# Transformer layer with rotary self-attention, cross-attention and top-two expert feed-forward

A Trainium2 kernel in raw Bass, and a series of changes to it. Each change is traced through the code, then its result is given.

One core runs projections, ALiBi self-attention, cross-attention, norms and a mixture of eight experts, with each engine's program written by hand and the engines ordered against one another only by semaphores. The prep stage splits query and key values into three bf16 parts: the vector engine fills QF and RF, the scalar engine copies them into parts, and the sync engine stores them to DRAM. Attention walks 16 heads with a three-slot operand ring, while two PSUM banks R carry the scores for the maxima, the shifts and the row sums between the tensor and vector engines through filled and freed counts. In the expert stage the tensor engine fills S banks, the scalar engine applies Gelu into the two halves of HID, second_layer accumulates into four banks OB, and the vector engine adds the gated results into AT. Initial credits on s_gelu, s_moe and s_moef stand for buffers that are free at the start.

## The inputs

The reference program's inputs, by name, type and shape:

~~~text
x: float32 [1, 2048, 256]
ctx_1024: float32 [1, 1601, 256]
mask_Bx1x1xS2_bf1: bool [1, 1, 1, 1601]
L0_attn_qkv_w: float32 [768, 256]
L0_attn_proj_w: float32 [256, 256]
L0_attn_proj_b: float32 [256]
L0_attn_slopes: float32 [16]
L0_xattn_Wq: float32 [256, 256]
L0_xattn_Wk: float32 [256, 256]
L0_xattn_Wv: float32 [256, 256]
L0_xattn_Wo: float32 [256, 256]
L0_ffn_router_w: float32 [8, 256]
L0_ffn_w1: float32 [8, 1024, 256]
L0_ffn_b1: float32 [8, 1024]
L0_ffn_w2: float32 [8, 256, 1024]
L0_ffn_b2: float32 [8, 256]
~~~

## The kernel

This version passes the check below. Parts that the changes do not touch are left out, as marked.

~~~python
from contextlib import ExitStack
import concourse.bass as bass
from concourse import mybir
import numpy as np
ALU = mybir.AluOpType
ACT = mybir.ActivationFunctionType
AX = mybir.AxisListType
F32 = mybir.dt.float32
BF16 = mybir.dt.bfloat16
U8 = mybir.dt.uint8
P = 128
N = 2048
C = 256
CT = C // P
H = 16
D = C // H
NX = 1601
NXP = -(-NX // P) * P
TT = N // P
QB = 512
NQB = N // QB
E = 8
F = 1024
FT = F // P
PARTS = 3
PAIRS = 6
BIAS_ROWS = 12
MASK_ROW = 12
S0 = 13
A_ROWS = S0 + PAIRS * D
B_ROWS = A_ROWS + PARTS
RING = 3
PRING = 6
MASKED = -1.0e38
SCALE = float(D) ** -0.5
MAX_BIAS = 8.0
EPS = 1e-5
HEADS_LOOPED = 12
class Plan:
    def __init__(self, nk, keys):
        self.nk = nk
        self.keys = keys
        self.chunk = keys // 4
        self.nu = NQB * nk
        self.np = self.nu // 2
        self.nb = self.nu // 4
        self.max_slots = self.nb - (3 if nk == 16 else 2)
        self.last_batch = [((q + 1) * nk - 1) // 4 for q in range(NQB)]
# ... lines 49 to 62 left out
    def saves(self, b, first):
        out = []
        for q in range(NQB):
            at = self.last_batch[q] + 2
            if at == b:
                out.append((q, 0))
            if at - self.nb == b and not first:
                out.append((q, -1))
        return out
    def ring_before(self, h):
        return 4 * TT + 2 + (4 * TT + 2 + NQB) * h - (0 if isinstance(h, int) and h == 0 else 1)
PROLOGUE = [("max", n // 4, n % 4) for n in range(4 * TT)] + [("shift", 0, 0)]
SELF = Plan(TT, N)
CROSS = Plan(NXP // P, NXP)
def width(item):
    return 2 if item[0] == "shift" else 1
def layer(nc, x, xT, ctxT, mask, wqkvT, wrotT, wpT, bp, slopes, xwqT, xwkT, xwvT, xwoT, rT, w1T, b1T, w2T, b2,
          cosT, sinT, constQ, constQX, constKL, constK0, ones3, ident, identb, dist, distT, sel, pick, out):
    with ExitStack() as ctx:
        def sb(name, shape, dt=F32):
            return ctx.enter_context(nc.sbuf_tensor(name, shape, dt))
        def ps(name, shape, dt=F32):
            return ctx.enter_context(nc.psum_tensor(name, shape, dt))
        def sem(name):
            return ctx.enter_context(nc.semaphore(name))
        X = sb("X", [P, TT, C])
        AT = sb("AT", [P, TT, C])
        XT = sb("XT", [P, CT, N])
        arena = sb("arena", [P, (TT + NXP // P) * C + CT * NXP])
        VA = arena[:, 0:TT * C].rearrange("p (t c) -> p t c", c=C)
        VX = arena[:, TT * C:(TT + NXP // P) * C].rearrange("p (t c) -> p t c", c=C)
        CX = arena[:, (TT + NXP // P) * C:].rearrange("p (k n) -> p k n", k=CT)
        HID = arena[:, 0:2 * FT * QB].rearrange("p (b f n) -> p b f n", b=2, f=FT)
        oper = sb("oper", [P, RING * 3 * N], BF16)
        QO = oper[:, 0:RING * N].rearrange("p (r n) -> p r n", r=RING)
        KO = oper[:, RING * N:].rearrange("p (r v n) -> p r v n", r=RING, v=2)
# ... lines 99 to 101 left out
        PT = sb("PT", [P, PRING, 2, QB])
# ... lines 103 to 105 left out
        OS = sb("OS", [P, 2, QB])
        VS = sb("VS", [P, RING, TT, 2 * D])
        SD = sb("SD", [P, RING, PARTS, P], BF16)
# ... lines 109 to 112 left out
        QF = flatPT[:, 2 * N:2 * N + 3 * QB].rearrange("p (b n) -> p b n", b=3)
        RF = flatAT[:, 6 * QB:8 * QB].rearrange("p (b n) -> p b n", b=2)
        parts = sb("parts", [P, 3, PARTS, QB], BF16)
        wqkv = sb("wqkv", [P, CT, 3 * C])
        wrot = sb("wrot", [P, CT, 2 * C])
        wp = sb("wp", [P, CT, C])
        xwq = sb("xwq", [P, CT, C])
        xwk = sb("xwk", [P, CT, C])
        xwv = sb("xwv", [P, CT, C])
        xwo = sb("xwo", [P, CT, C])
        bpS = sb("bpS", [P, C])
        b2S = sb("b2S", [E, C])
        b1S = sb("b1S", [P, E * FT])
        b1E = sb("b1E", [P, 2, FT])
        rS = sb("rS", [P, CT, E])
        idf = sb("idf", [P, P])
        idb = sb("idb", [P, P], BF16)
        dS = sb("dS", [P, P], BF16)
        dTS = sb("dTS", [P, P], BF16)
        selS = sb("selS", [P, D + 1])
        slB = sb("slB", [P, H])
        sl8 = sb("sl8", [P, H])
        slP = sb("slP", [P, PARTS, H], BF16)
        slPF = sb("slPF", [P, PARTS, H])
        slR = sb("slR", [P, H])
        slopeDiag = sb("slopeDiag", [P, 2, PARTS, P], BF16)
        slRow = sb("slRow", [6 * H, 8])
        slRowB = sb("slRowB", [6 * H, 4], BF16)
        mU8 = sb("mU8", [1, NX], U8)
        mRow = sb("mRow", [1, NXP], BF16)
        CM = sb("CM", [P, TT, 4])
        NM = sb("NM", [P, TT])
        NR = sb("NR", [P, TT])
        SH = sb("SH", [P, PARTS, TT], BF16)
        MT = sb("MT", [PARTS * TT, P], BF16)
        RC = sb("RC", [P, 2, 4, 1])
        ATT = sb("ATT", [P, 2, CT, P])
        stats = sb("stats", [P, 2, 6])
        agg = sb("agg", [P, 2, 2])
        var = sb("var", [P, 2, 5])
        L = sb("L", [P, TT, E])
        G = sb("G", [P, TT, E])
        rank = sb("rank", [P, TT, E])
        cmp_ = sb("cmp_", [P, TT, E])
        beat = sb("beat", [P, TT, E])
        top = sb("top", [P, TT, 1])
        pickS = sb("pickS", [6 * H, PARTS])
        GT = PT[0:E, 0:2, :, :].rearrange("p a b c -> p (a b c)")
        S = [ps(f"S{i}", [P, 2, QB]) for i in range(2)]
        O = [ps(f"O{i}", [P, QB]) for i in range(2)]
        R = [ps(f"R{i}", [P, QB]) for i in range(2)]
        qD = nc.dram_tensor("qD", [PARTS, C, N], BF16).ap()
        kD = nc.dram_tensor("kD", [PARTS, C, N], BF16).ap()
        qxD = nc.dram_tensor("qxD", [PARTS, C, N], BF16).ap()
        kxD = nc.dram_tensor("kxD", [PARTS, C, NXP], BF16).ap()
        slD = nc.dram_tensor("slD", [6 * H, N], BF16).ap()
        sdD = nc.dram_tensor("sdD", [H * P, PARTS * P], BF16).ap()
# ... lines 170 to 234 left out
        SA, XA = Att("self"), Att("cross")
        block = ctx.enter_context(nc.Block())
        def items_of(kind, n):
            return [(kind, half, c * n, n) for half in range(CT) for c in range(4)]
# ... lines 239 to 241 left out
        NPREP = len(PREP1)
        def head_steps(engine, body):
            body(0, 0, 0)
            with engine.Fori(0, HEADS_LOOPED // RING) as it:
                for c in range(RING):
                    h = it * RING + (1 + c)
                    body(h, (1 + c) % RING, it + (1 + c) // RING)
            for h in range(HEADS_LOOPED + 1, H):
                body(h, h % RING, h // RING)
        @block.sync
        def _(sp):
            sp.dma_start(XT[:, :, :], xT.rearrange("(k p) n -> p k n", p=P)).then_inc(s_x, 16)
            sp.dma_start(wqkv[:, :, :], wqkvT.rearrange("(k p) n -> p k n", p=P)).then_inc(s_w, 16)
            sp.dma_start(wrot[:, :, :], wrotT.rearrange("(k p) n -> p k n", p=P)).then_inc(s_w, 16)
            sp.dma_start(cosS, cosT).then_inc(s_rope, 16)
            sp.dma_start(sinS, sinT).then_inc(s_rope, 16)
            sp.dma_start(CX[:, :, 0:NX], ctxT.rearrange("(k p) n -> p k n", p=P)).then_inc(s_c, 16)
            for w, src in ((xwk, xwkT), (xwv, xwvT), (xwq, xwqT), (wp, wpT), (xwo, xwoT)):
# ... lines 260 to 262 left out
            sp.dma_start(b2S[:, :], b2).then_inc(s_m, 16)
            sp.dma_start(b1S[:, :], b1T).then_inc(s_m, 16)
            sp.dma_start(rS[:, :, :], rT.rearrange("(k p) n -> p k n", p=P)).then_inc(s_m, 16)
            for r in range(RING):
                sp.dma_start(QO[0:S0, r, :], constQ).then_inc(s_const, 16)
                sp.dma_start(KO[0:S0, r, 0, :], constKL).then_inc(s_const, 16)
                sp.dma_start(KO[0:S0, r, 1, :], constK0).then_inc(s_const, 16)
                for v in range(2):
                    sp.dma_start(KO[A_ROWS:B_ROWS, r, v, :], ones3).then_inc(s_const, 16)
            def store_parts(items, first):
                for n, (kind, half, c0, w) in enumerate(items):
                    i = first + n
                    sp.wait_ge(s_lo, i + 1)
                    sp.dma_start(dest[kind][:, half * P:(half + 1) * P, c0:c0 + w].rearrange("s r c -> r s c"),
                                 parts[:, i % 3, :, 0:w]).then_inc(s_st[i % 3], 16)
# ... lines 278 to 289 left out
            def attention_loads(A, plan, qsrc, ksrc):
                alibi = A is SA
                def load(h, c):
# ... lines 293 to 298 left out
                    for v in range(2 if alibi else 1):
                        k = KO[S0:A_ROWS, c, v, 0:plan.keys]
                        row = 0
                        for part, times in ((0, 3), (1, 2), (2, 1)):
                            sp.dma_start(k[row:row + times * D, :],
                                         ksrc[part:part + 1, rows, :].to_broadcast([times, D, plan.keys])).then_inc(ld, 16)
                            row += times * D
                    if alibi:
                        srows = bass.ds(h * 6, 6)
                        sp.dma_start(QO[0:BIAS_ROWS:2, c, :], slD[srows, :]).then_inc(ld, 16)
                        sp.dma_start(KO[1:BIAS_ROWS:2, c, 0, :], slD[srows, :]).then_inc(ld, 16)
                        sp.dma_start(SD[:, c, :, :].rearrange("p s j -> p (s j)"), sdD[bass.ds(h * P, P), :]).then_inc(ld, 16)
                def place_shift(h, c):
                    sp.wait_ge(A.freed, plan.ring_before(h))
                    for s in range(PARTS):
                        sp.dma_start(QO[A_ROWS + s:A_ROWS + s + 1, c, :],
                                     MT[s * TT:(s + 1) * TT, :]).then_inc(A.shift_loaded, 16)
# ... lines 316 to 318 left out
                def step(h, c, turn):
                    whole = isinstance(h, int)
                    if not (whole and (h == 0 or h + 2 >= H)):
                        sp.wait_ge(A.scores, plan.np * h)
                        load(h + 2, (c + 2) % RING)
                    if not (whole and h + 1 >= H):
                        place_shift(h + 1, (c + 1) % RING)
# ... lines 326 to 328 left out
            for r in range(RING):
                sp.dma_start(QO[0:S0, r, :], constQX).then_inc(s_mrow, 16)
                sp.dma_start(KO[0:BIAS_ROWS, r, 0, :], constK0[0:BIAS_ROWS, :]).then_inc(s_mrow, 16)
                if r == 0:
                    sp.wait_ge(s_mask, 2)
# ... lines 334 to 338 left out
            def load_w1(e, b):
                sp.dma_start(W1[:, b, :, :], w1T[bass.ds(e * C, C), :].rearrange("(k p) f -> p k f", p=P)).then_inc(s_w1[b], 16)
            def load_w2(e, b):
                sp.dma_start(W2[:, b, :, :], w2T[bass.ds(e * F, F), :].rearrange("(f p) c -> p f c", p=P)).then_inc(s_w2[b], 16)
            sp.wait_ge(XA.scores, CROSS.np * H)
            for e in range(2):
                load_w1(e, e)
                load_w2(e, e)
            with sp.Fori(0, E // 2 - 1) as it:
                for b in range(2):
                    e = it * 2 + b
                    sp.wait_ge(s_hid, e * (4 * FT) + 4 * FT)
                    load_w1(e + 2, b)
                    sp.wait_ge(s_moe, e * TT + TT + 4)
                    load_w2(e + 2, b)
            for t in range(TT):
                sp.wait_ge(s_xn, 2 * TT + t + 1)
                sp.dma_start(out[t * P:(t + 1) * P, :], X[:, t, :]).then_inc(s_out, 16)
            sp.wait_ge(s_out, 16 * TT)
        @block.gpsimd
        def _(pool):
            pool.dma_start(slB[:, :], slopes.partition_broadcast(P)).then_inc(s_k, 16)
            pool.dma_start(slRow[:, 0:1],
                           slopes.rearrange("(h s o) -> h s o", s=1, o=1).to_broadcast([H, 6, 1])).then_inc(s_k, 16)
            pool.dma_start(mU8[:, :], mask).then_inc(s_k, 16)
            for dst, src in ((idf, ident), (idb, identb), (dS, dist), (dTS, distT), (selS, sel), (pickS, pick)):
                pool.dma_start(dst[:, :], src).then_inc(s_k, 16)
            pool.memset(CX[:, :, NX:NXP], 0.0).then_inc(s_zero, 1)
# ... lines 367 to 369 left out
            def stage(A, plan, V):
                nk = plan.nk
                def step(h, c, turn):
                    if not (isinstance(h, int) and h < RING):
                        pool.wait_ge(A.pv, plan.nb * (h - RING + 1))
                    pool.tensor_copy(VS[:, c, 0:nk, 0:D], V[:, 0:nk, bass.ds(h * D, D)]).then_inc(A.v, 1)
                step(0, 0, 0)
                step(1, 1, 0)
# ... lines 378 to 389 left out
        def _(pe):
# ... lines 391 to 405 left out
            def v_proj(src, wt, off, n, first):
                for t in range(n):
                    i = first + t
                    if i >= 2:
                        pe.wait_ge(s_vs, i - 1)
                    for k in range(CT):
                        mm = pe.matmul(R[i % 2][:, 0:C], src[:, k, t * P:(t + 1) * P], wt[:, k, off:off + C],
                                       start=(k == 0), stop=(k == CT - 1))
                    mm.then_inc(s_v, 1)
# ... lines 415 to 422 left out
            def attention(A, plan):
                alibi = A is SA
                nk, ch = plan.nk, plan.chunk
                def ring_item(item, pos, bank, h, c):
                    kind, a, b = item
                    if kind == "shift":
                        pe.wait_ge(A.freed, pos)
                    elif not isinstance(pos, int) or pos >= 2:
                        pe.wait_ge(A.freed, pos - 1)
                    slot = R[bank % 2]
                    if kind == "max":
# ... lines 434 to 461 left out
                def loads_due(h, c2):
                    per = 16 * (12 if alibi else 6)
                    if isinstance(h, int):
                        return per * ((h + 1) // RING + 1)
                    return turn_now[0] * per
# ... lines 467 to 486 left out
                def pv_batch(b, h, c):
                    pe.wait_ge(A.exps, plan.np * h + (2 * b + 2))
                    for u in range(4 * b, 4 * b + 4):
                        qb, kt = u // nk, u % nk
                        if kt == 0 and not (isinstance(h, int) and h == 0 and qb < 2):
                            pe.wait_ge(A.saved, h * NQB + (qb - 1))
                        g = kt % 4
                        mm = pe.matmul(O[qb % 2][32 * g:32 * g + 32, :], VS[:, c, kt, :],
                                       PT[:, (c * plan.np + u // 2) % PRING, u % 2, :],
                                       start=(kt < 4), stop=(kt + 4 >= nk), skip_group_check=True)
                    mm.then_inc(A.pv, 1)
                def step(h, c, turn):
                    whole = isinstance(h, int)
                    first, last = whole and h == 0, whole and h == H - 1
                    turn_now[0] = turn + (1 if c == RING - 1 else 0) + 1
                    pos = plan.ring_before(h)
                    static = plan.ring_before(0 if first else 1)
                    pe.wait_ge(A.shift_loaded, (h + 1) * 16 * PARTS)
                    off = 0
                    for b in range(plan.nb):
                        items = plan.ring_items(b, first, last)
                        cut = -(-len(items) // 2)
                        for half in range(2):
                            p = 2 * b + half
                            if not (first and p < 2):
                                pe.wait_ge(A.exps, plan.np * h + (p - 1))
                            scores_unit(2 * p, h, c)
                            scores_unit(2 * p + 1, h, c).then_inc(A.scores, 1)
                            for item in (items[:cut], items[cut:])[half]:
                                ring_item(item, pos + off, static + off, h, c)
                                off += width(item)
                        if b == 0:
                            if not first:
                                pv_batch(plan.nb - 1, h - 1, (c - 1) % RING)
                            pe.wait_ge(A.v, h + 1)
                        else:
                            pv_batch(b - 1, h, c)
# ... lines 524 to 534 left out
            def project_norm(call, A, plan, w):
                pe.wait_ge(A.freed, plan.ring_before(H) - (4 * TT + 2) + 1)
                b0 = call * TT
                for s in range(TT + 3):
# ... lines 539 to 581 left out
            for t in range(TT):
                mm = pe.transpose(S[t // 8][0:E, t // 4 % 2, (t % 4) * P:(t % 4 + 1) * P], G[:, t, :], idf[:, :])
            mm.then_inc(s_gt, 1)
            pe.wait_ge(s_gts, 4)
            for t in range(TT):
                if t >= 2:
                    pe.wait_ge(s_acc0, t - 1)
                pe.matmul(O[t % 2][:, 0:C], GT[:, t * P:(t + 1) * P], b2S[:, :], start=True, stop=True).then_inc(s_b2, 1)
            pe.wait_ge(s_acc0, TT)
            HB = [S[0][:, 0, :], S[0][:, 1, :], S[1][:, 0, :], S[1][:, 1, :]]
            OB = [O[0], O[1], R[0], R[1]]
            pe.sem_inc(s_gelu, 4)
            pe.sem_inc(s_moe, 4)
            pe.sem_inc(s_moef, 4)
            def first_layer(e, b, tb):
                for f in range(FT):
                    n = tb * FT + f
                    pe.wait_ge(s_gelu, e * (4 * FT) + n + 1)
                    for k in range(CT):
                        mm = pe.matmul(HB[f % 4], W1[:, b, k, f * P:(f + 1) * P], XT[:, k, tb * QB:(tb + 1) * QB],
                                       start=(k == 0), stop=(k == CT - 1))
                    mm.then_inc(s_hid, 1)
            def second_layer(e, b, tb):
                pe.wait_ge(s_gelu, e * (4 * FT) + (tb + 1) * FT + 4)
                for j in range(4):
                    pe.wait_ge(s_moef, e * TT + tb * 4 + j + 1)
                    for f in range(FT):
                        mm = pe.matmul(OB[j][:, 0:C], HID[:, tb % 2, f, j * P:(j + 1) * P], W2[:, b, f, :],
                                       start=(f == 0), stop=(f == FT - 1))
                    mm.then_inc(s_moe, 1)
            with pe.Fori(0, E // 2) as it:
                for b in range(2):
                    e = it * 2 + b
                    pe.wait_ge(s_w1[b], it * 16 + 16)
                    first_layer(e, b, 0)
                    pe.wait_ge(s_w2[b], it * 16 + 16)
                    for tb in range(1, 4):
                        first_layer(e, b, tb)
# ... lines 620 to 622 left out
        def _(act):
            def prep(items, first):
                n = len(items)
                for s in range(n + 1):
                    if s < n:
                        i, w = first + s, items[s][3]
                        act.wait_ge(s_q, i + 1)
                        if i >= 3:
                            act.wait_ge(s_st[i % 3], 16 * (i // 3))
                        act.activation(parts[:, i % 3, 0, 0:w], QF[:, i % 3, 0:w], ACT.Copy).then_inc(s_hi, 1)
                    if s >= 1:
                        i, w = first + s - 1, items[s - 1][3]
                        act.wait_ge(s_r, i + 1)
                        act.activation(parts[:, i % 3, 1, 0:w], RF[:, i % 2, 0:w], ACT.Copy).then_inc(s_mi, 1)
            def v_save(V, n, first):
                for t in range(n):
                    i = first + t
                    act.wait_ge(s_v, i + 1)
                    act.activation(V[:, t, :], R[i % 2][:, 0:C], ACT.Copy).then_inc(s_vs, 1)
            prep(PREP1[0:16], 0)
            v_save(VA, TT, 0)
            prep(PREP1[16:], 16)
            v_save(VX, NXP // P, TT)
            def attention(A, plan):
                def save(q, h):
                    act.wait_ge(A.pv, plan.nb * h + (plan.last_batch[q] + 1))
                    if not (isinstance(h, int) and h == 0 and q < 2):
                        act.wait_ge(A.sums, h * NQB + (q - 1))
                    act.activation(OS[:, q % 2, :], O[q % 2][:, :], ACT.Copy).then_inc(A.saved, 1)
                def step(h, c, turn):
                    first = isinstance(h, int) and h == 0
                    for b in range(plan.nb):
                        for p in (2 * b, 2 * b + 1):
                            act.wait_ge(A.scores, plan.np * h + (p + 1))
                            if not (first and p < PRING):
                                act.wait_ge(A.pv, plan.nb * h + (p // 2 - PRING // 2 + 1))
                            act.activation(PT[:, (c * plan.np + p) % PRING, :, :], S[(c * plan.np + p) % 2][:, :, :],
                                           ACT.Exp).then_inc(A.exps, 1)
                            if p % 2 == 0:
                                for q, back in plan.saves(b, first):
                                    save(q, h + back)
# ... lines 664 to 667 left out
            def root(i):
                act.wait_ge(s_var, i + 1)
                act.activation(var[:, i % 2, 1:2], var[:, i % 2, 0:1], ACT.Sqrt).then_inc(s_sd, 1)
            def transposes(call):
                b0 = call * TT
                for s in range(TT + 3):
                    if s < TT:
# ... lines 675 to 677 left out
                        act.activation(ATT[:, s % 2, :, :].rearrange("p k j -> p (k j)"), S[0][:, s % 2, 0:C],
                                       ACT.Copy).then_inc(s_att, 1)
                    if 1 <= s <= TT:
                        root(b0 + s - 1)
                    t = s - 3
                    if t >= 0:
                        act.wait_ge(s_xt, b0 + t + 1)
                        act.activation(XT[:, :, t * P:(t + 1) * P], O[t % 2][:, 0:C].rearrange("p (k j) -> p k j", k=CT),
                                       ACT.Copy).then_inc(s_xts, 1)
            attention(SA, SELF)
            transposes(0)
            prep(PREP2, NPREP)
            attention(XA, CROSS)
            transposes(1)
            act.wait_ge(s_gc, 2)
            act.activation(G[:, :, :], cmp_[:, :, :], ACT.Exp).then_inc(s_ge, 1)
            act.wait_ge(s_gt, 1)
            for j in range(4):
                act.activation(GT[:, j * QB:(j + 1) * QB], S[j // 2][0:E, j % 2, :], ACT.Copy).then_inc(s_gts, 1)
            HB = [S[0][:, 0, :], S[0][:, 1, :], S[1][:, 0, :], S[1][:, 1, :]]
            with act.Fori(0, E // 2) as it:
                for b in range(2):
                    e = it * 2 + b
                    act.activation(b1E[:, b, :], b1S[:, bass.ds(e * FT, FT)], ACT.Copy).then_inc(s_b1, 1)
                    act.wait_ge(s_b1, e + 1)
                    for tb in range(4):
                        act.wait_ge(s_moe, e * TT + tb * 4)
                        for f in range(FT):
                            act.wait_ge(s_hid, e * (4 * FT) + tb * FT + f + 1)
                            act.activation(HID[:, tb % 2, f, :], HB[f % 4], ACT.Gelu,
                                           bias=b1E[:, b, f:f + 1]).then_inc(s_gelu, 1)
            for t in range(TT):
                root(2 * TT + t)
        @block.vector
        def _(dve):
            links = {}
            def link(ins, s):
                links[s] = links.get(s, 0) + 1
                ins.then_inc(s, 1)
                dve.wait_ge(s, links[s])
            dve.wait_ge(s_k, 16 * 9)
            link(dve.memset(slopeF, 1.0), s_chain)
            link(dve.tensor_scalar(slRow[:, 1:2], slRow[:, 0:1], MAX_BIAS, None, ALU.mult), s_chain)
            link(dve.tensor_copy(slRowB[:, 0:1], slRow[:, 1:2]), s_chain)
            link(dve.tensor_tensor(slRow[:, 2:3], slRow[:, 1:2], slRowB[:, 0:1], ALU.subtract), s_chain)
            link(dve.tensor_copy(slRowB[:, 1:2], slRow[:, 2:3]), s_chain)
            link(dve.tensor_tensor(slRowB[:, 2:3], slRow[:, 2:3], slRowB[:, 1:2], ALU.subtract), s_chain)
            link(dve.tensor_tensor(slRow[:, 3:6], slRowB[:, 0:3], pickS[:, :], ALU.mult), s_chain)
            link(dve.tensor_reduce(slRow[:, 6:7], slRow[:, 3:6], AX.X, ALU.add), s_chain)
            dve.tensor_scalar(slopeF, slopeF, slRow[:, 6:7], None, ALU.mult).then_inc(s_sl, 1)
            link(dve.tensor_scalar(sl8[:, :], slB[:, :], MAX_BIAS, None, ALU.mult), s_chain)
            link(dve.tensor_copy(slP[:, 0, :], sl8[:, :]), s_chain)
            link(dve.tensor_tensor(slR[:, :], sl8[:, :], slP[:, 0, :], ALU.subtract), s_chain)
# ... lines 731 to 733 left out
            for h in range(H):
                if h >= 2:
                    dve.wait_ge(s_sdo[h % 2], 16 * (h // 2))
                for s in range(PARTS):
                    ins = dve.tensor_scalar(slopeDiag[:, h % 2, s, :], idf[:, :], slPF[:, s, h:h + 1], None, ALU.mult)
                ins.then_inc(s_sdr, 1)
            link(dve.memset(mRow[:, :], MASKED), s_mask)
            dve.tensor_scalar(mRow[:, 0:NX], mU8[:, :], -1.0, -MASKED, ALU.add, ALU.mult).then_inc(s_mask, 1)
            dve.wait_ge(s_m, 16 * 5)
            link(dve.tensor_tensor(X[:, :, :], X[:, :, :], bpS[:, :].unsqueeze(1).to_broadcast([P, TT, C]), ALU.add), s_chain)
            def prep(items, first):
                n = len(items)
                for s in range(n + 2):
                    if s < n:
                        i = first + s
                        kind, half, c0, w = items[s]
                        dve.wait_ge(s_prep, i + 1)
                        if i >= 3:
                            dve.wait_ge(s_r, i - 2)
                        if kind in "qk":
                            if i >= 2:
                                dve.wait_ge(s_q, i - 1)
                            dve.tensor_tensor(T1[:, i % 2, 0:w], S[i % 2][:, 0, 0:w], cosS[:, c0:c0 + w], ALU.mult)
                            ins = dve.tensor_tensor(T2[:, i % 2, 0:w], S[i % 2][:, 1, 0:w], sinS[:, c0:c0 + w], ALU.mult)
                            ins.then_inc(s_prepfree, 1)
                            dve.wait_ge(s_prepfree, i + 1)
                            dve.tensor_tensor(QF[:, i % 3, 0:w], T1[:, i % 2, 0:w], T2[:, i % 2, 0:w], ALU.add).then_inc(s_q, 1)
                        else:
                            dve.tensor_scalar(QF[:, i % 3, 0:w], S[i % 2][:, 0, 0:w], SCALE if kind == "xq" else 1.0, None,
                                              ALU.mult).then_inc(s_prepfree, 1)
                            dve.wait_ge(s_prepfree, i + 1)
                            dve.sem_inc(s_q, 1)
                    if 1 <= s <= n:
                        i, w = first + s - 1, items[s - 1][3]
                        dve.wait_ge(s_hi, i + 1)
                        if i >= 2:
                            dve.wait_ge(s_lo, i - 1)
                        dve.tensor_tensor(RF[:, i % 2, 0:w], QF[:, i % 3, 0:w], parts[:, i % 3, 0, 0:w], ALU.subtract).then_inc(s_r, 1)
                    if s >= 2:
                        i, w = first + s - 2, items[s - 2][3]
                        dve.wait_ge(s_mi, i + 1)
                        dve.tensor_tensor(parts[:, i % 3, 2, 0:w], RF[:, i % 2, 0:w], parts[:, i % 3, 1, 0:w], ALU.subtract).then_inc(s_lo, 1)
            dve.wait_ge(s_rope, 32)
            prep(PREP1[0:16], 0)
            prep(PREP1[16:], 16)
            def attention(A, plan):
                ch = plan.chunk
                def ring_item(item, pos, bank, h):
                    kind, a, b = item
                    slot = R[bank % 2]
                    if kind == "max":
                        dve.wait_ge(A.filled, pos + 1)
                        dve.tensor_reduce(CM[:, a, b:b + 1], slot[:, 0:ch], AX.X, ALU.max).then_inc(A.freed, 1)
                        if (a, b) == (TT - 1, 3):
                            n = (h + 1) * 4
                            dve.wait_ge(A.freed, pos + 1)
                            dve.tensor_reduce(NM[:, :], CM[:, :, :], AX.X, ALU.max, negate=True).then_inc(A.chain, 1)
                            dve.wait_ge(A.chain, n + 1)
# ... lines 792 to 795 left out
                            dve.tensor_copy(SH[:, 1, :], NR[:, :]).then_inc(A.chain, 1)
                            dve.wait_ge(A.chain, n + 4)
                            dve.tensor_tensor(SH[:, 2, :], NR[:, :], SH[:, 1, :], ALU.subtract).then_inc(A.cols, 1)
                    elif kind == "shift":
                        dve.wait_ge(A.filled, pos + 2)
                        if not (isinstance(h, int) and h < 0):
                            dve.wait_ge(A.shift_loaded, (h + 1) * (16 * PARTS))
                        dve.tensor_copy(MT[:, :], slot[0:PARTS * TT, 0:P // 2].bitcast(BF16)).then_inc(A.freed, 2)
                    else:
                        dve.wait_ge(A.filled, pos + 1)
                        g = (h + b) * NQB + a
                        v = slot[:, 0:P].rearrange("p (t j) -> p t j", j=32)
                        dve.reciprocal(RC[:, a % 2, :, :], v[:, :, D:D + 1]).then_inc(A.sums, 1)
                        dve.wait_ge(A.sums, g + 1)
                        dve.tensor_tensor(AT[:, 4 * a:4 * a + 4, bass.ds((h + b) * D, D)], v[:, :, 0:D],
                                          RC[:, a % 2, :, :].to_broadcast([P, 4, D]), ALU.mult).then_inc(A.freed, 1)
                def step(h, c, turn):
                    whole = isinstance(h, int)
                    first, last = whole and h == 0, whole and h == H - 1
                    pos, bank, off = plan.ring_before(h), plan.ring_before(0 if first else 1), 0
                    for b in range(plan.nb):
                        for item in plan.ring_items(b, first, last):
                            ring_item(item, pos + off, bank + off, h)
                            off += width(item)
                pos = 0
                for item in PROLOGUE:
                    ring_item(item, pos, pos, -1)
                    pos += width(item)
# ... lines 824 to 829 left out
            def norms(call):
                for s in range(TT + 1):
                    if s < TT:
                        b = s % 2
                        y = X[:, s, :] if call < 2 else AT[:, s, :]
                        if call < 2:
                            dve.wait_ge(s_pj, call * TT + s + 1)
                            link(dve.tensor_tensor(y, S[1][:, b, 0:C], y, ALU.add), s_ln)
                        link(dve.bn_stats(stats[:, b, :], y), s_ln)
                        link(dve.bn_aggr(agg[:, b, :], stats[:, b, :]), s_ln)
                        dve.tensor_scalar(var[:, b, 0:1], agg[:, b, 1:2], EPS, None, ALU.add).then_inc(s_var, 1)
                    if s >= 1:
                        t, b = s - 1, (s - 1) % 2
                        y = X[:, t, :] if call < 2 else AT[:, t, :]
                        dve.wait_ge(s_sd, call * TT + t + 1)
                        link(dve.reciprocal(var[:, b, 2:3], var[:, b, 1:2]), s_ln)
                        link(dve.scalar_tensor_tensor(out=var[:, b, 3:4], in0=var[:, b, 2:3], scalar=var[:, b, 2:3],
                                                      in1=var[:, b, 0:1], op0=ALU.mult, op1=ALU.mult), s_ln)
                        link(dve.tensor_scalar(var[:, b, 3:4], var[:, b, 3:4], -0.5, 1.5, ALU.mult, ALU.add), s_ln)
                        link(dve.tensor_tensor(var[:, b, 4:5], var[:, b, 2:3], var[:, b, 3:4], ALU.mult), s_ln)
                        dve.tensor_scalar(X[:, t, :], y, agg[:, b, 0:1], var[:, b, 4:5], ALU.subtract, ALU.mult).then_inc(s_xn, 1)
            attention(SA, SELF)
            norms(0)
# ... lines 853 to 856 left out
            def glink(ins):
                gc[0] += 1
                ins.then_inc(s_gc, 1)
                dve.wait_ge(s_gc, gc[0])
# ... lines 861 to 863 left out
            glink(dve.tensor_reduce(top[:, :, 0], L[:, :, :], AX.X, ALU.max))
            glink(dve.tensor_tensor(cmp_[:, :, :], L[:, :, :], top[:, :, :].to_broadcast([P, TT, E]), ALU.subtract))
            glink(dve.memset(rank[:, :, :], 0.0))
            for j in range(E):
                lj = L[:, :, j:j + 1]
                if j + 1 < E:
                    glink(dve.tensor_tensor(beat[:, :, j + 1:E], lj.to_broadcast([P, TT, E - 1 - j]), L[:, :, j + 1:E], ALU.is_ge))
                glink(dve.tensor_tensor(beat[:, :, 0:j + 1], lj.to_broadcast([P, TT, j + 1]), L[:, :, 0:j + 1], ALU.is_gt))
                glink(dve.tensor_tensor(rank[:, :, :], rank[:, :, :], beat[:, :, :], ALU.add))
            glink(dve.tensor_scalar(rank[:, :, :], rank[:, :, :], 2.0, None, ALU.is_lt))
            dve.wait_ge(s_ge, 1)
            glink(dve.tensor_tensor(G[:, :, :], G[:, :, :], rank[:, :, :], ALU.mult))
            glink(dve.tensor_reduce(top[:, :, 0], G[:, :, :], AX.X, ALU.add))
            glink(dve.reciprocal(top[:, :, :], top[:, :, :]))
            dve.tensor_tensor(G[:, :, :], G[:, :, :], top[:, :, :].to_broadcast([P, TT, E]), ALU.mult).then_inc(s_g, 1)
            for t in range(TT):
                dve.wait_ge(s_b2, t + 1)
                dve.tensor_tensor(AT[:, t, :], O[t % 2][:, 0:C], X[:, t, :], ALU.add).then_inc(s_acc0, 1)
            dve.wait_ge(s_acc0, TT)
            dve.wait_ge(s_g, 1)
            OB = [O[0], O[1], R[0], R[1]]
            with dve.Fori(0, E) as e:
                for t in range(TT):
                    dve.wait_ge(s_moe, e * TT + (t + 1 + 4))
                    dve.scalar_tensor_tensor(out=AT[:, t, :], in0=OB[t % 4][:, 0:C], scalar=G[:, t, bass.ds(e, 1)],
                                             in1=AT[:, t, :], op0=ALU.mult, op1=ALU.add).then_inc(s_moef, 1)
            dve.wait_ge(s_moef, 4 + E * TT)
            norms(2)
def _tables():
    import ml_dtypes
    bf = ml_dtypes.bfloat16
    pos = np.arange(N)
    inv = (np.float32(1.0) / np.float32(10000.0) ** (np.arange(0, D, 2, dtype=np.float32) / np.float32(D))).astype(np.float32)
    freqs = (pos.astype(np.float32)[:, None] * inv[None, :]).astype(np.float32)
    cos, sin = np.cos(freqs).T, np.sin(freqs).T
    root = np.float32(SCALE ** 0.5)
    cosT = np.tile(np.concatenate([cos, cos]), (P // D, 1)).astype(np.float32) * root
    sinT = np.tile(np.concatenate([-sin, sin]), (P // D, 1)).astype(np.float32) * root
    hi, lo = pos // P * P, pos % P
    q = np.zeros((S0, N), np.float32)
    kl = np.zeros((S0, N), np.float32)
    for s in range(PARTS):
        q[4 * s + 1], q[4 * s + 3] = -hi, -lo
        kl[4 * s], kl[4 * s + 2] = hi, lo
    q[MASK_ROW] = 1.0
    qx = np.zeros((S0, N), np.float32)
    qx[MASK_ROW] = 1.0
    sel = np.zeros((P, D + 1), np.float32)
    for g in range(4):
        sel[32 * g + np.arange(D + 1), np.arange(D + 1)] = 1.0
    j = np.arange(P)
    dist = np.minimum(j[None, :] - j[:, None], 0)
    pick = np.zeros((6 * H, PARTS), np.float32)
    pick[np.arange(6 * H), np.arange(6 * H) % 6 // 2] = 1.0
    return {
        "cosT": cosT, "sinT": sinT, "constQ": q.astype(bf), "constQX": qx.astype(bf), "constKL": kl.astype(bf),
        "constK0": np.zeros((S0, N), bf), "ones3": np.ones((PARTS, N), bf), "ident": np.eye(P, dtype=np.float32),
        "identb": np.eye(P).astype(bf), "dist": dist.astype(bf), "distT": dist.T.astype(bf), "sel": sel, "pick": pick,
    }
def kernel(**inputs):
    import concourse.bacc as _bacc
    from concourse.bass_utils import run_bass_kernel_spmd as _run
    i = {k: np.asarray(v) for k, v in inputs.items()}
    qkv = i["L0_attn_qkv_w"]
    rot = np.arange(2 * C).reshape(-1, 2, D // 2)[:, ::-1].reshape(-1)
    a = {
        "x": i["x"][0], "xT": i["x"][0].T, "ctxT": i["ctx_1024"][0].T,
        "mask": i["mask_Bx1x1xS2_bf1"].reshape(1, NX).view(np.uint8),
        "wqkvT": qkv.T, "wrotT": qkv[rot].T, "wpT": i["L0_attn_proj_w"].T, "bp": i["L0_attn_proj_b"],
        "slopes": i["L0_attn_slopes"], "xwqT": i["L0_xattn_Wq"].T, "xwkT": i["L0_xattn_Wk"].T,
        "xwvT": i["L0_xattn_Wv"].T, "xwoT": i["L0_xattn_Wo"].T, "rT": i["L0_ffn_router_w"].T,
        "w1T": i["L0_ffn_w1"].transpose(0, 2, 1).reshape(E * C, F),
        "b1T": i["L0_ffn_b1"].reshape(E * FT, P).T,
        "w2T": i["L0_ffn_w2"].transpose(0, 2, 1).reshape(E * F, C), "b2": i["L0_ffn_b2"],
    }
    a.update(_tables())
    nc = _bacc.Bacc("TRN2", target_bir_lowering=False, num_devices=1)
    arrays, aps = {}, {}
    for name, v in a.items():
        v = np.ascontiguousarray(v)
        arrays[f"in_{name}_dram"] = v
        aps[name] = nc.dram_tensor(f"in_{name}_dram", v.shape, mybir.dt.from_np(v.dtype), kind="ExternalInput").ap()
    aps["out"] = nc.dram_tensor("out_0_dram", (1, N, C), F32, kind="ExternalOutput").ap().rearrange("o n c -> (o n) c")
    layer(nc, **aps)
    r = _run(nc, [arrays], core_ids=[0])
    return r.results[0]["out_0_dram"]
~~~

## The check

Each version is built for the chip and then run in the instruction-level simulator with its race detector on. The run must end, and the outputs must be finite and agree with the reference within bounds. A version can fail by a data race (a PSUM bank conflict among them), a semaphore race, a deadlock, NaN or inf, wrong values, a read of memory that it has not written, or a refusal by the build. The simulator fills memory that was never written with NaN and refuses most reads of bytes that still belong to an earlier tile.

## Change 1, to the kernel above

~~~diff
--- before.py
+++ after.py
@@ -123,7 +123,7 @@
         bpS = sb("bpS", [P, C])
         b2S = sb("b2S", [E, C])
         b1S = sb("b1S", [P, E * FT])
-        b1E = sb("b1E", [P, 2, FT])
+        b1E = sb("b1E", [P, FT])
         rS = sb("rS", [P, CT, E])
         idf = sb("idf", [P, P])
         idb = sb("idb", [P, P], BF16)
@@ -695,17 +695,15 @@
             for j in range(4):
                 act.activation(GT[:, j * QB:(j + 1) * QB], S[j // 2][0:E, j % 2, :], ACT.Copy).then_inc(s_gts, 1)
             HB = [S[0][:, 0, :], S[0][:, 1, :], S[1][:, 0, :], S[1][:, 1, :]]
-            with act.Fori(0, E // 2) as it:
-                for b in range(2):
-                    e = it * 2 + b
-                    act.activation(b1E[:, b, :], b1S[:, bass.ds(e * FT, FT)], ACT.Copy).then_inc(s_b1, 1)
-                    act.wait_ge(s_b1, e + 1)
-                    for tb in range(4):
-                        act.wait_ge(s_moe, e * TT + tb * 4)
-                        for f in range(FT):
-                            act.wait_ge(s_hid, e * (4 * FT) + tb * FT + f + 1)
-                            act.activation(HID[:, tb % 2, f, :], HB[f % 4], ACT.Gelu,
-                                           bias=b1E[:, b, f:f + 1]).then_inc(s_gelu, 1)
+            with act.Fori(0, E) as e:
+                act.activation(b1E[:, :], b1S[:, bass.ds(e * FT, FT)], ACT.Copy).then_inc(s_b1, 1)
+                act.wait_ge(s_b1, e + 1)
+                for tb in range(4):
+                    act.wait_ge(s_moe, e * TT + tb * 4)
+                    for f in range(FT):
+                        act.wait_ge(s_hid, e * (4 * FT) + tb * FT + f + 1)
+                        act.activation(HID[:, tb % 2, f, :], HB[f % 4], ACT.Gelu,
+                                       bias=b1E[:, f:f + 1]).then_inc(s_gelu, 1)
             for t in range(TT):
                 root(2 * TT + t)
         @block.vector
~~~

The two-slot bias buffer b1E becomes one slot, and the scalar engine's expert loop runs E turns of one expert instead of E // 2 turns of two. Two things are to be checked: whether the Copy into b1E for the next expert is ordered after the last Gelu that reads b1E as its bias, and whether the s_b1, s_moe and s_hid thresholds take the same values for every expert.

In the new loop `act.activation(b1E[:, :], b1S[:, bass.ds(e * FT, FT)], ACT.Copy)` has no wait of its own, so the last wait ahead of it belongs to the previous expert's final Gelu, tb = 3 and f = 7. For expert 0 that wait is s_hid >= 32. The tensor engine issues this group, n = 31, after `pe.wait_ge(s_gelu, e * (4 * FT) + n + 1)`, which is 32, and `pe.sem_inc(s_gelu, 4)` supplies 4 of them. So 28 Gelus are known to be complete, and of block tb = 3 only f = 0 to 3.

Gelus f = 4 to 7 read b1E[:, f:f + 1] with nothing to signal their end to the Copy, which rewrites all eight columns. Sharing a queue does not close the gap: the Trainium skill, page "ScalarE: Activation LUTs", measures back-to-back ACTIVATEs overlapping.

The thresholds are unchanged. e still runs 0 to 7 with one s_b1 increment per turn, so `e + 1`, `e * TT + tb * 4` and the s_hid count keep their values. The Copy for expert 1 races with the bias read of f = 4.

Verdict: it fails with a data race.

Result: the version failed with a data race.

~~~text
RaceCondition: Single-core race (core 0)
WRITE(b1E) without proper synchronization with prior op READ(b1E) which is Activation instruction #1280, but this WRITE is only synchronized with Activation instructions through #1279.
Prior Instruction I-11465 : ACT Activation wait:S[hidden_ready]>=R[Activation_tmp_11462] out=[dt.float32@arena_set+6144:[[10752, 128], [1, 512]]] in=[dt.float32@S0_set:[[1024, 128], [1, 512]], dt.float32@b1E_set+4:[[8, 128], [1, 1]], 1, 0] func=ActivationFunctionType.Gelu  update:S[gelu_done]++1
Current Instruction I-11332 : ACT Activation out=[dt.float32@b1E_set:[[8, 128], [1, 8]]] in=[dt.float32@b1S_set:R[Activation_tmp_11330][[64, 128], [1, 8]], 0, 1, 0] func=ActivationFunctionType.Copy  update:S[expert_bias_ready]++1
~~~

## Change 2, to the kernel above

~~~diff
--- before.py
+++ after.py
@@ -591,7 +591,7 @@
             HB = [S[0][:, 0, :], S[0][:, 1, :], S[1][:, 0, :], S[1][:, 1, :]]
             OB = [O[0], O[1], R[0], R[1]]
             pe.sem_inc(s_gelu, 4)
-            pe.sem_inc(s_moe, 4)
+            pe.sem_inc(s_moe, 8)
             pe.sem_inc(s_moef, 4)
             def first_layer(e, b, tb):
                 for f in range(FT):
@@ -701,7 +701,7 @@
                     act.activation(b1E[:, b, :], b1S[:, bass.ds(e * FT, FT)], ACT.Copy).then_inc(s_b1, 1)
                     act.wait_ge(s_b1, e + 1)
                     for tb in range(4):
-                        act.wait_ge(s_moe, e * TT + tb * 4)
+                        act.wait_ge(s_moe, e * TT + tb * 4 + 4)
                         for f in range(FT):
                             act.wait_ge(s_hid, e * (4 * FT) + tb * FT + f + 1)
                             act.activation(HID[:, tb % 2, f, :], HB[f % 4], ACT.Gelu,
@@ -884,14 +884,14 @@
             OB = [O[0], O[1], R[0], R[1]]
             with dve.Fori(0, E) as e:
                 for t in range(TT):
-                    dve.wait_ge(s_moe, e * TT + (t + 1 + 4))
+                    dve.wait_ge(s_moe, e * TT + (t + 1 + 8))
                     dve.scalar_tensor_tensor(out=AT[:, t, :], in0=OB[t % 4][:, 0:C], scalar=G[:, t, bass.ds(e, 1)],
                                              in1=AT[:, t, :], op0=ALU.mult, op1=ALU.add).then_inc(s_moef, 1)
             dve.wait_ge(s_moef, 4 + E * TT)
             norms(2)
 def _tables():
-    import ml_dtypes
-    bf = ml_dtypes.bfloat16
+    def bf(v):
+        return (np.ascontiguousarray(v, dtype=np.float32).view(np.uint32) >> 16).astype(np.uint16)
     pos = np.arange(N)
     inv = (np.float32(1.0) / np.float32(10000.0) ** (np.arange(0, D, 2, dtype=np.float32) / np.float32(D))).astype(np.float32)
     freqs = (pos.astype(np.float32)[:, None] * inv[None, :]).astype(np.float32)
@@ -916,9 +916,9 @@
     pick = np.zeros((6 * H, PARTS), np.float32)
     pick[np.arange(6 * H), np.arange(6 * H) % 6 // 2] = 1.0
     return {
-        "cosT": cosT, "sinT": sinT, "constQ": q.astype(bf), "constQX": qx.astype(bf), "constKL": kl.astype(bf),
-        "constK0": np.zeros((S0, N), bf), "ones3": np.ones((PARTS, N), bf), "ident": np.eye(P, dtype=np.float32),
-        "identb": np.eye(P).astype(bf), "dist": dist.astype(bf), "distT": dist.T.astype(bf), "sel": sel, "pick": pick,
+        "cosT": cosT, "sinT": sinT, "constQ": bf(q), "constQX": bf(qx), "constKL": bf(kl),
+        "constK0": bf(np.zeros((S0, N))), "ones3": bf(np.ones((PARTS, N))), "ident": np.eye(P, dtype=np.float32),
+        "identb": bf(np.eye(P)), "dist": bf(dist), "distT": bf(dist.T), "sel": sel, "pick": pick,
     }
 def kernel(**inputs):
     import concourse.bacc as _bacc
@@ -943,6 +943,8 @@
         v = np.ascontiguousarray(v)
         arrays[f"in_{name}_dram"] = v
         aps[name] = nc.dram_tensor(f"in_{name}_dram", v.shape, mybir.dt.from_np(v.dtype), kind="ExternalInput").ap()
+        if v.dtype == np.uint16:
+            aps[name] = aps[name].bitcast(BF16)
     aps["out"] = nc.dram_tensor("out_0_dram", (1, N, C), F32, kind="ExternalOutput").ap().rearrange("o n c -> (o n) c")
     layer(nc, **aps)
     r = _run(nc, [arrays], core_ids=[0])
~~~

The initial credit on s_moe rises from 4 to 8 with the scalar and vector waits raised by 4, and the bf16 tables become shifted uint16 words viewed as BF16. Two things are to be checked: whether the sync engine's wait on s_moe before load_w2 covers every second_layer matmul that reads W2[:, b], and whether every table value survives the 16-bit shift exactly.

Each of the 16 second_layer groups of an expert reads W2[:, b] and adds 1 to s_moe, so expert 0 is finished at 8 + 16 = 24. The sync engine's line still reads `sp.wait_ge(s_moe, e * TT + TT + 4)`, which is 20 for e = 0. Eight of those are credit, leaving 12 groups, t = 0 to 11. The four groups of tb = 3 may still be reading W2[:, 0] when `load_w2(e + 2, b)` sends expert 2 into that slot.

The s_hid wait before it does not help. It counts 32 first_layer groups, while second_layer for tb = 3 starts only after s_gelu reaches 36, which is 4 of credit and all 32 Gelus, each behind its own s_hid count.

The tables hold multiples of 128 up to 1920, integers up to 127 in size, zeros and ones. Each fits 8 significant bits, which the upper half of an fp32 word carries, so the shift drops only zeros. The scalar and vector waits rose with the credit. The DMA write into W2 races with the matmuls of tb = 3.

Verdict: it fails with a data race.

Result: the version failed with a data race.

~~~text
RaceCondition: Single-core race (core 0)
WRITE(oper) without proper synchronization with prior op READ(oper) which is PE instruction #8803, but this WRITE is only synchronized with PE instructions through #8794. The current op is SDMA packets on HWDGE queue of SP (qSPDynamicHW) engines 0,1,2,3,4,5,6,7,8,9,10,11,12,13,14,15 (#478 on engine 0).
Prior Instruction I-8493 :  PE Matmult wait:S[expert_added]>=R[PE_tmp_8490] out=[dt.float32@O1_set:[[512, 128], [1, 256]]] in=[dt.float32@oper_set+4096:[[9216, 128], [1, 256]], dt.float32@arena_set+4224:[[10752, 128], [1, 128]]] start_tensor_calc=True stop_tensor_calc=False tile_size=(128, 128) tile_position=(0, 0) 
[cut]
~~~

## Change 3, to the kernel above

~~~diff
--- before.py
+++ after.py
@@ -748,11 +748,7 @@
                         i = first + s
                         kind, half, c0, w = items[s]
                         dve.wait_ge(s_prep, i + 1)
-                        if i >= 3:
-                            dve.wait_ge(s_r, i - 2)
                         if kind in "qk":
-                            if i >= 2:
-                                dve.wait_ge(s_q, i - 1)
                             dve.tensor_tensor(T1[:, i % 2, 0:w], S[i % 2][:, 0, 0:w], cosS[:, c0:c0 + w], ALU.mult)
                             ins = dve.tensor_tensor(T2[:, i % 2, 0:w], S[i % 2][:, 1, 0:w], sinS[:, c0:c0 + w], ALU.mult)
                             ins.then_inc(s_prepfree, 1)
~~~

The vector engine's prep drops its s_r wait before QF is written and its s_q wait before T1 and T2 are written. Two things are to be checked: whether the remaining waits order each write of QF[:, i % 3] after both reads of item i - 3, and whether they order the writes of T1[:, i % 2] and T2[:, i % 2] after the add of item i - 2.

QF[:, i % 3] of item i - 3 has two readers: the scalar Copy that raises s_hi and the vector subtraction into RF that raises s_r. In the step before item i, the vector engine runs `dve.wait_ge(s_hi, i + 1)` for item i - 2, a count of i - 1, so the Copies through item i - 2 are done. In the same step it waits s_mi >= i - 2 for item i - 3. The scalar engine issues that Copy only after `act.wait_ge(s_r, i + 1)` for item i - 3, so the subtraction that read QF is done as well. Both reads are closed.

T1[:, i % 2] and T2[:, i % 2] are read by the add of item i - 2, which raises s_q to i - 1. The s_hi >= i - 1 already passed comes from a scalar Copy that itself waited s_q >= i - 1, so that add has ended.

At a call's start the argument still holds. The call prep(PREP1[0:16], 0) runs through step 17, waiting s_hi 16 and s_mi 16, before item 16 begins.

Verdict: it passes the check.

Result: the version passed the check.

## Change 4, to the kernel above

~~~diff
--- before.py
+++ after.py
@@ -349,7 +349,7 @@
                     e = it * 2 + b
                     sp.wait_ge(s_hid, e * (4 * FT) + 4 * FT)
                     load_w1(e + 2, b)
-                    sp.wait_ge(s_moe, e * TT + TT + 4)
+                    sp.wait_ge(s_moe, e * TT + TT + 8)
                     load_w2(e + 2, b)
             for t in range(TT):
                 sp.wait_ge(s_xn, 2 * TT + t + 1)
@@ -591,7 +591,7 @@
             HB = [S[0][:, 0, :], S[0][:, 1, :], S[1][:, 0, :], S[1][:, 1, :]]
             OB = [O[0], O[1], R[0], R[1]]
             pe.sem_inc(s_gelu, 4)
-            pe.sem_inc(s_moe, 4)
+            pe.sem_inc(s_moe, 8)
             pe.sem_inc(s_moef, 4)
             def first_layer(e, b, tb):
                 for f in range(FT):
@@ -701,7 +701,7 @@
                     act.activation(b1E[:, b, :], b1S[:, bass.ds(e * FT, FT)], ACT.Copy).then_inc(s_b1, 1)
                     act.wait_ge(s_b1, e + 1)
                     for tb in range(4):
-                        act.wait_ge(s_moe, e * TT + tb * 4)
+                        act.wait_ge(s_moe, e * TT + tb * 4 + 4)
                         for f in range(FT):
                             act.wait_ge(s_hid, e * (4 * FT) + tb * FT + f + 1)
                             act.activation(HID[:, tb % 2, f, :], HB[f % 4], ACT.Gelu,
@@ -884,7 +884,7 @@
             OB = [O[0], O[1], R[0], R[1]]
             with dve.Fori(0, E) as e:
                 for t in range(TT):
-                    dve.wait_ge(s_moe, e * TT + (t + 1 + 4))
+                    dve.wait_ge(s_moe, e * TT + (t + 1 + 8))
                     dve.scalar_tensor_tensor(out=AT[:, t, :], in0=OB[t % 4][:, 0:C], scalar=G[:, t, bass.ds(e, 1)],
                                              in1=AT[:, t, :], op0=ALU.mult, op1=ALU.add).then_inc(s_moef, 1)
             dve.wait_ge(s_moef, 4 + E * TT)
~~~

The initial credit on s_moe rises from 4 to 8, and the sync, scalar and vector waits on s_moe each rise by 4. Two things are to be checked: whether every wait on s_moe stands for the same second_layer matmuls under the new credit, and whether the scalar engine's first wait, now 4 instead of 0, is met without the tensor engine needing a Gelu first.

s_moe now holds 8 plus one per second_layer group, 16 groups per expert. The sync wait `e * TT + TT + 8` stands for e * 16 + 16 groups, all readers of W2[:, b] for expert e. The scalar wait `e * TT + tb * 4 + 4` stands for e * 16 + tb * 4 - 4, the groups through block tb - 2, which was the last reader of HID[:, tb % 2]. The vector wait `t + 1 + 8` stands for e * 16 + t + 1, group t itself. With 4 of credit the unraised thresholds gave the same three counts.

For e = 0 the scalar thresholds are 4 and 8 at tb = 0 and 1, and `pe.sem_inc(s_moe, 8)` alone meets both. It stands before the tensor engine's expert loop, behind `pe.wait_ge(s_acc0, TT)`. Those counts come from vector adds of the b2 matmuls, which need `pe.wait_ge(s_gts, 4)`, and the four GT copies precede the scalar expert loop. No Gelu is in that chain.

At tb = 2 the threshold 12 asks for the four groups of tb = 0. They wait s_gelu >= 12, which is 4 of credit and the eight Gelus of tb = 0, already issued.

Verdict: it passes the check.

Result: the version passed the check.

## Change 5, on top of change 4

~~~diff
--- before.py
+++ after.py
@@ -701,7 +701,7 @@
                     act.activation(b1E[:, b, :], b1S[:, bass.ds(e * FT, FT)], ACT.Copy).then_inc(s_b1, 1)
                     act.wait_ge(s_b1, e + 1)
                     for tb in range(4):
-                        act.wait_ge(s_moe, e * TT + tb * 4 + 4)
+                        act.wait_ge(s_moe, e * TT + tb * 4)
                         for f in range(FT):
                             act.wait_ge(s_hid, e * (4 * FT) + tb * FT + f + 1)
                             act.activation(HID[:, tb % 2, f, :], HB[f % 4], ACT.Gelu,
@@ -890,8 +890,8 @@
             dve.wait_ge(s_moef, 4 + E * TT)
             norms(2)
 def _tables():
-    import ml_dtypes
-    bf = ml_dtypes.bfloat16
+    def bf(v):
+        return (np.ascontiguousarray(v, dtype=np.float32).view(np.uint32) >> 16).astype(np.uint16)
     pos = np.arange(N)
     inv = (np.float32(1.0) / np.float32(10000.0) ** (np.arange(0, D, 2, dtype=np.float32) / np.float32(D))).astype(np.float32)
     freqs = (pos.astype(np.float32)[:, None] * inv[None, :]).astype(np.float32)
@@ -916,9 +916,9 @@
     pick = np.zeros((6 * H, PARTS), np.float32)
     pick[np.arange(6 * H), np.arange(6 * H) % 6 // 2] = 1.0
     return {
-        "cosT": cosT, "sinT": sinT, "constQ": q.astype(bf), "constQX": qx.astype(bf), "constKL": kl.astype(bf),
-        "constK0": np.zeros((S0, N), bf), "ones3": np.ones((PARTS, N), bf), "ident": np.eye(P, dtype=np.float32),
-        "identb": np.eye(P).astype(bf), "dist": dist.astype(bf), "distT": dist.T.astype(bf), "sel": sel, "pick": pick,
+        "cosT": cosT, "sinT": sinT, "constQ": bf(q), "constQX": bf(qx), "constKL": bf(kl),
+        "constK0": bf(np.zeros((S0, N))), "ones3": bf(np.ones((PARTS, N))), "ident": np.eye(P, dtype=np.float32),
+        "identb": bf(np.eye(P)), "dist": bf(dist), "distT": bf(dist.T), "sel": sel, "pick": pick,
     }
 def kernel(**inputs):
     import concourse.bacc as _bacc
@@ -943,6 +943,8 @@
         v = np.ascontiguousarray(v)
         arrays[f"in_{name}_dram"] = v
         aps[name] = nc.dram_tensor(f"in_{name}_dram", v.shape, mybir.dt.from_np(v.dtype), kind="ExternalInput").ap()
+        if v.dtype == np.uint16:
+            aps[name] = aps[name].bitcast(BF16)
     aps["out"] = nc.dram_tensor("out_0_dram", (1, N, C), F32, kind="ExternalOutput").ap().rearrange("o n c -> (o n) c")
     layer(nc, **aps)
     r = _run(nc, [arrays], core_ids=[0])
~~~

The scalar engine's s_moe threshold drops by 4 while the credit stays 8, and the bf16 tables become shifted uint16 words viewed as BF16. Two things are to be checked: whether every table value survives the 16-bit shift exactly, and whether the s_moe wait ensures that second_layer has finished reading HID[:, tb % 2] before Gelu writes that half again.

The tables contain hi, multiples of 128 up to 1920, lo up to 127, dist down to -127, and otherwise zeros and ones. All need at most 8 significant bits. The upper 16 bits of an fp32 word hold the sign, the exponent and 8 significant bits, so `>> 16` discards only zeros, and `bitcast(BF16)` reads the same numbers back.

With 8 of credit, `act.wait_ge(s_moe, e * TT + tb * 4)` asks for e * 16 + tb * 4 - 8 groups, one block short of block tb - 2, the last reader of HID[:, tb % 2]. The order comes from s_hid. In the version it starts from, Gelu of block tb waits for block tb - 2, and first_layer at f = 4 waits through s_gelu for Gelu f = 0 of its block. That can only proceed if the tensor queue holds second_layer of block tb - 2 ahead of first_layer of block tb, counting blocks across experts.

The Trainium skill, page "TensorE: Matmul & The Clock Gate", states that MATMULs complete in program order. So the s_hid count before each Gelu certifies that the older reads of that half have ended.

Verdict: it passes the check.

Result: the version passed the check.

## Change 6, on top of change 4

~~~diff
--- before.py
+++ after.py
@@ -884,7 +884,7 @@
             OB = [O[0], O[1], R[0], R[1]]
             with dve.Fori(0, E) as e:
                 for t in range(TT):
-                    dve.wait_ge(s_moe, e * TT + (t + 1 + 8))
+                    dve.wait_ge(s_moe, e * TT + (t + 1 + 4))
                     dve.scalar_tensor_tensor(out=AT[:, t, :], in0=OB[t % 4][:, 0:C], scalar=G[:, t, bass.ds(e, 1)],
                                              in1=AT[:, t, :], op0=ALU.mult, op1=ALU.add).then_inc(s_moef, 1)
             dve.wait_ge(s_moef, 4 + E * TT)
~~~

The vector engine's s_moe threshold in the expert accumulation goes from t + 1 + 8 to t + 1 + 4 while the credit on s_moe stays 8. Two things are to be checked: whether that wait ensures that the second_layer group for token tile t is complete in OB[t % 4] before it is read, and whether each s_moef increment frees a bank whose current result has been consumed.

Group t of expert e is finished in OB[t % 4] when s_moe reaches 8 + e * 16 + t + 1. The vector engine now waits `e * TT + (t + 1 + 4)`, which is 5 for e = 0 and t = 0, below the credit from `pe.sem_inc(s_moe, 8)`. So `scalar_tensor_tensor` reads O[0][:, 0:C] with no expert matmul known to be finished; that bank last held the b2 product of token tile 14. Tiles 1 to 3 pass on credit as well.

On the other side, group 0 writes O[0] after `pe.wait_ge(s_moef, e * TT + tb * 4 + j + 1)`, which is 1 and is met by `pe.sem_inc(s_moef, 4)`. Neither instruction waits for the other. O[0] is 512 fp32 per partition, one 2 KiB bank on all 128 partitions, and the Trainium skill, page "PSUM — Partial Sum Buffer", makes any two of these engines on one bank and quadrant at the same time a collision, reads included.

The s_moef increments fail too: group 4 waits for 5, one add, and that add read the bank without waiting for group 0. The first break is the unordered read and write of O[0].

Verdict: it fails with a data race.

Result: the version failed with a data race.

~~~text
PsumBankConflict: PSUM bank conflict (core 0): PE WRITE(O0) and the earlier DVE READ(O0) both use PSUM bank 4, partitions 0-31, and nothing orders them: the earlier instruction is DVE instruction #3027 and engine PE is only synchronized with DVE instructions through #3026. Two engines may not access one 2048-byte PSUM bank within the same 32-partition quadrant at the same time, reads included and whether or not their bytes overlap (here partitions 0-127 on DVE and 0-127 on PE): the bank is one single-ported RAM per partition and the hardware does not arbitrate. On trn2 the NEFF runs to completion and NRT reports TRAINIUM_NC_ERROR_TYPE_PSUM_COLLISION (NRT_EXEC_COMPLETED_WITH_ERR, code 1004), a colliding read can return corrupted data and a colliding Activation or DVE write is mostly dropped; measured for every pairing of a PE write, an Activation read or write and a DVE read or write in one block, clean across quadrants and across banks. Order the two with a semaphore wait, or put them on different banks. (neuron-cc's scheduler fences such pairs, in a pass concourse does not run; Tile serializes the accesses to each PSUM bank.)
[cut]
~~~
